# A change to a kernel

A Trainium2 kernel in raw Bass. Each change is traced through the code before it is run; then its result is given, and at the end why.

## The inputs

From the reference program:

~~~python
kernel_name = 'mk_adaln_attn_ffn_d1_seqx_r8_5a3939'
~~~

The reference program's inputs, by name, type and shape:

~~~text
x: float32 [32, 32, 512]
itok_B_0_30: int32 [32]
itok_B_0_7: int32 [32]
L0_cond_weights: float32 [32, 32, 32]
L0_attn_wq: float32 [512, 512]
L0_attn_wk: float32 [512, 512]
L0_attn_wv: float32 [512, 512]
L0_attn_wo: float32 [512, 512]
L0_cond2_W: float32 [512, 512]
L0_cond2_Wr: float32 [8, 512]
L0_cond2_A: float32 [8, 16, 512]
L0_cond2_B: float32 [8, 512, 16]
L0_ffn_up: float32 [16, 32, 128]
L0_ffn_down: float32 [16, 128, 32]
L0_ffn_perm: int32 [512]
~~~

## The kernel

This version passes the check below. Parts that the changes do not touch are left out, as marked.

~~~python
from contextlib import ExitStack
import numpy as np
import concourse.bass as bass
from concourse import mybir
F32 = mybir.dt.float32
F32R = mybir.dt.float32r
I32 = mybir.dt.int32
U32 = mybir.dt.uint32
BF16 = mybir.dt.bfloat16
ALU = mybir.AluOpType
ACT = mybir.ActivationFunctionType
AX_X = mybir.AxisListType.X
P = 128
B, T, D = 32, 32, 512
NH, HD = 32, 16
E, R = 8, 16
FH, FD, FM = 16, 32, 128
LANG_BIAS, SCALING = 5.0, 2.0
KC = D // P
TILES = B * T // P
BT = P // T
GT = 2
G = TILES // GT
# ... lines 24 to 30 stand in the diff
_W = 0
for _name, _n in [("ident", P), ("cos", T), ("sin", T), ("causal", T), ("head", HG), ("seq", BT),
                  ("pos", 1), ("expert", E), ("expert16", E)]:
# ... lines 34 to 36 left out
def constants():
# ... lines 38 to 47 left out
    put("sin", np.where((p % HD < HD // 2)[:, None], -np.sin(by_row), np.sin(by_row)))
    put("causal", np.where(np.arange(T)[None] <= (p % T)[:, None], 0.0, MASKED))
    put("head", (p // HD % HG)[:, None] == np.arange(HG)[None])
    put("seq", (p // T)[:, None] == np.arange(BT)[None])
    put("pos", (p % T)[:, None])
# ... lines 53 to 59 stand in the diff
            return ctx.enter_context(nc.sbuf_tensor(name, shape, dt))
        def sem(name):
            return ctx.enter_context(nc.semaphore(name))
        WT = {n: sb(f"{n}T", [P, 2, KC, D], F32R) for n in ("wq", "wk", "wv", "wo", "w2")}
        aT = sb("aT", [P, 2, KC, P], F32R)
# ... lines 65 to 71 stand in the diff
        xs = sb("xs", [P, XS, GT, D])
        wg = sb("wg", [P, TILES, T])
        wbd = sb("wbd", [P, GT, BT, T])
        xc = sb("xc", [P, 2, KC, N], F32R)
        qr = sb("qr", [P, KC, N])
        kr = sb("kr", [P, KC, N])
        rot = sb("rot", [P, 2, N])
        kbd = sb("kbd", [P, GT, KC, BT, HG * T])
        vz = sb("vz", [P, GT, NH // 2, 3 * HD])
# ... lines 81 to 92 stand in the diff
        act0, act1 = (act[:, r, :, :, :].rearrange("p a b n -> p (a b n)") for r in range(2))
        pbd0 = pbd[:, 0, :, :, :].rearrange("p b c d -> p (b c d)")
        raw = {"wq": rows_of(pbd0), "wk": rows_of(act0), "wv": rows_of(act1), "wo": rows_of(act0)}
# ... lines 96 to 109 stand in the diff
            return 4 * g + i if g else min(i + 1, 3)
        def pT(i):
            return pr[:, (i - 1) % 5, :, :]
        act_flat = act[:, 0, :, :, :].rearrange("p a b n -> p (a b n)")
        lg = act_flat[0:E, 0:N]
# ... lines 115 to 118 left out
        def cut(*shape):
            n = int(np.prod(shape))
            v = small[:, _s[0]:_s[0] + n]
            _s[0] += n
            return v if len(shape) == 1 else v.rearrange("p (a b) -> p a b", a=shape[0])
        mx, sm = cut(4, NH // 2), cut(4, NH // 2)
        langf = cut(TILES)
        bias = cut(TILES, E)
        unused = cut(G)
# ... lines 128 to 134 stand in the diff
        ident = con("ident")
        BANKS = {"A": 2, "S": 2, "F": 4}
        rings = {r: [ctx.enter_context(nc.psum_tensor(f"ps_{r}{i}", [P, 512], F32)) for i in range(n)]
                 for r, n in BANKS.items()}
        full = {r: [sem(f"{r}{i}_full") for i in range(n)] for r, n in BANKS.items()}
        free = {r: [sem(f"{r}{i}_free") for i in range(n)] for r, n in BANKS.items()}
        def A(g, k):
            return "A", 8 * g + k
        def S_scores(g, i):
            return "S", 4 * g + 2 * max(0, g - 1) + i
        def S_down(g, h):
            return "S", 4 * min(g + 2, G) + 2 * g + h
        F_AT = {}
        def f_fill(*names):
            for name in names:
# ... lines 150 to 166 stand in the diff
            return A(G, t) if g == G - 1 else Fi(g, "PV", t)
        def prep(name, k=0):
            return Fi(name, k)
# ... lines 170 to 177 left out
        COND, Q, K_, V = 0, 2, 4, 6
        def bank(item):
            r, n = item
            return rings[r][n % BANKS[r]]
        def wait_free(eng, item):
            r, n = item
            if n >= BANKS[r]:
                eng.wait_ge(free[r][n % BANKS[r]], n // BANKS[r])
        def wait_full(eng, item):
            r, n = item
            eng.wait_ge(full[r][n % BANKS[r]], n // BANKS[r] + 1)
        def wait_read(eng, item):
            r, n = item
            eng.wait_ge(free[r][n % BANKS[r]], n // BANKS[r] + 1)
# ... lines 192 to 203 left out
        def wait_pv(eng, n):
            tile, c = n // 4, n % 4
            if c == 3:
                wait_full(eng, PVi(tile // GT, tile % GT))
            else:
                eng.wait_ge(pv_done, 3 * tile + c + 1)
        def s_full(item):
            return full[item[0]][item[1] % BANKS[item[0]]]
        def s_free(item):
            return free[item[0]][item[1] % BANKS[item[0]]]
        d_x = [sem(f"d_x{g}") for g in range(G)]
# ... lines 215 to 221 stand in the diff
        idx_ready = sem("idx_ready")
        setup = sem("setup")
# ... lines 224 to 230 stand in the diff
        kbd_v, kbd_p, scored = sem("kbd_v"), sem("kbd_p"), sem("scored")
        maxed, exped = sem("maxed"), sem("exped")
        mask_ready = sem("mask_ready")
# ... lines 234 to 252 stand in the diff
            wq_rows = wq.rearrange("(c p) k -> p c k", p=P)
            sp.dma_start(raw["wq"][:, 0:2, :], wq_rows[:, 0:2, :]).then_inc(d_w["wq"], 16)
            load_x(0)
            sp.dma_start(raw["wq"][:, 2:4, :], wq_rows[:, 2:4, :]).then_inc(d_wq2, 16)
            sp.wait_ge(d_wg, 16 * GT)
            load_w("wk")
            load_w("wv")
            sp.wait_ge(d_seq, 16)
            sp.dma_start(rows, seq_rows).then_inc(d_rows, 16)
            load_x(1)
            sp.wait_ge(d_rows, 16)
            sp.dma_start(wg[:, GT:TILES, :],
                         rows.rearrange("(t b) (c d) -> (b c) t d", b=BT, c=T)[:, GT:TILES, :]).then_inc(d_wgs, 16)
            wait_w(sp, "wk")
            load_w("wo")
# ... lines 268 to 291 stand in the diff
            pool.memset(pbd[:, 1, :, :, :], 0.0).then_inc(pbd_zero, 1)
            def cond_rows(t):
                pool.indirect_dma_start(out=wg[:, t, :], out_offset=None,
                                        in_=wcond.rearrange("s c d -> (s c) d"),
                                        in_offset=bass.IndirectOffsetOnAxis(ap=idx[:, t:t + 1], axis=0)
                                        ).then_inc(d_wg, 16)
            def cond_seqs():
                pool.indirect_dma_start(out=seq_rows, out_offset=None,
                                        in_=wcond.rearrange("s c d -> s (c d)"),
                                        in_offset=bass.IndirectOffsetOnAxis(
                                            ap=ids[0:B, 2, 0:1].bitcast(U32), axis=0)
                                        ).then_inc(d_seq, 16)
            def perm_rows():
                for c in range(KC):
                    pool.indirect_dma_start(out=raw_w2b[c], out_offset=None, in_=w2b,
                                            in_offset=bass.IndirectOffsetOnAxis(
                                                ap=permc[:, c:c + 1].bitcast(U32), axis=0)
                                            ).then_inc(d_w["w2b"], 16)
            def rope(g, i):
# ... lines 311 to 313 left out
                pool.tensor_tensor(rv, rv, con("sin").unsqueeze(1).to_broadcast([P, 2 * N // T, T]),
                                   ALU.mult).then_inc(rot_sin, 1)
                pool.wait_ge(rot_sin, ropes_to(g, i))
                wait_read(pool, A(g, (Q, K_)[i // 2] + i % 2))
                pool.tensor_tensor(dst, dst, rv, ALU.add).then_inc(roped, 1)
            def k_blocks(g, t, c):
# ... lines 320 to 326 left out
                pool.tensor_tensor(
# ... lines 328 to 330 left out
                    ALU.mult).then_inc(kbd_p, 1)
            def wo_los():
                for h in range(2):
                    rows = slice(2 * h, 2 * h + 2)
# ... lines 335 to 340 stand in the diff
                pool.tensor_tensor(pr[:, i, :, :], pr[:, i, :, :],
                                   mx[:, i, :].unsqueeze(2).to_broadcast([P, NH // 2, T]),
                                   ALU.mult).then_inc(normed, 1)
# ... lines 344 to 349 left out
            pool.wait_ge(d_w["wk"], 16)
# ... lines 351 to 356 left out
            wait_w(pool, "wq")
            pool.memset(pbd[:, 0, :, :, :], 0.0).then_inc(pbd_zero, 1)
            for g in range(G):
# ... lines 360 to 367 left out
                if g + 1 < G:
                    for i in range(1, 4):
                        rope(g + 1, i)
# ... lines 371 to 376 stand in the diff
                pe.matmul(dst, hi_l, hi_r, start=start, stop=False, skip_group_check=skip)
                pe.matmul(dst, hi_l, lo_r, start=False, stop=False, skip_group_check=skip)
                return pe.matmul(dst, lo_l, hi_r, start=False, stop=stop, skip_group_check=skip)
            def prep_w2(k):
                it = prep("w2", k)
                wait_free(pe, it)
                for c in range(KC):
                    last = pe.transpose(bank(it)[:, P * c:P * c + P], raw_w2b[c][:, P * k:P * k + P], ident)
                last.then_inc(s_full(it), 1)
            def prep_b():
                it = prep("b")
                wait_free(pe, it)
                for c in range(KC):
                    last = pe.transpose(bank(it)[:, P * c:P * c + P], raw_w2b[c][:, D:WB], ident)
                last.then_inc(s_full(it), 1)
            def cond(g, t):
# ... lines 393 to 396 left out
                for c in range(KC):
                    last = pe.matmul(bank(it)[:, P * c:P * c + P], xs[:, g % XS, t, P * c:P * c + P],
                                     wbd[:, t, :, :], start=True, stop=True)
                last.then_inc(s_full(it), 1)
            def qk(g, name, first, i):
                W = WT[name]
                if name == "wq" and i == 0:
                    for t in range(GT):
                        wait_read(pe, A(g, COND + t))
                it = A(g, first + i)
                wait_free(pe, it)
                for h in range(2):
                    c = 2 * i + h
                    for k in range(KC):
                        if g == 0 and c == 0 and k % 2 == 0:
                            wait_w(pe, name, k // 2 + 1)
                        last = mm3(bank(it)[:, N * h:N * h + N],
# ... lines 414 to 416 left out
            def v(g, t):
                it = A(g, V + t)
                wait_free(pe, it)
                W = WT["wv"]
                for k in range(KC):
                    last = mm3(bank(it)[:, :], xc[:, 0, k, P * t:P * t + P], xc[:, 1, k, P * t:P * t + P],
                               W[:, 0, k, :], W[:, 1, k, :], k == 0, k == KC - 1)
                last.then_inc(s_full(it), 1)
            def scores(g, t):
# ... lines 426 to 433 left out
                for c in range(KC):
                    wait_kbd(pe, g, t, c)
                    for b in range(BT):
                        at = P * t + T * b
                        for r in range(2):
                            rows = slice(P // 2 * r, P // 2 * r + P // 2)
                            last = pe.matmul(bank(its[r])[T * b:T * b + T, P * c:P * c + P],
                                             qr[rows, c, at:at + T], kbd[rows, t, c, b, :], start=False, stop=True,
                                             skip_group_check=True)
                            if c == KC - 1 and b == BT - 1:
                                last.then_inc(s_full(its[r]), 1)
                    if c < KC - 1:
                        last.then_inc(scored, 1)
            def pv(g, t, c):
                it = PVi(g, t)
                if c == 0:
                    wait_free(pe, it)
                    wait_read(pe, A(g, V + t))
                n = 8 * g + 4 * t + c
                pe.wait_ge(pbd_a, n // 2 + 1)
                for e in range(2):
                    for j in range(4):
                        last = pe.matmul(bank(it)[32 * j:32 * j + 32, P * c:P * c + P],
                                         vz[:, t, 4 * c + j, HD * e:HD * e + 2 * HD],
# ... lines 458 to 494 stand in the diff
                wait_read(pe, Fi(g, "LR"))
                for t in range(GT):
                    last = pe.transpose(bank(it)[:, E * t:E * t + E], lg[:, P * t:P * t + P], ident[0:E, 0:E])
                last.then_inc(s_full(it), 1)
            def turn_gates(g):
# ... lines 500 to 502 left out
                for t in range(GT):
                    last = pe.transpose(bank(it)[:, P * t:P * t + P],
                                        gex[:, t, :, :].rearrange("p e r -> p (e r)"), ident)
                last.then_inc(s_full(it), 1)
            def experts_base(g, c):
# ... lines 508 to 510 left out
                W, h = WT["w2"], c % 2
# ... lines 512 to 514 left out
            def experts_lora(g, i):
                it = Fi(g, "W", i)
                pe.wait_ge(hg_ready, g + 1)
                for h in range(2):
                    c = 2 * i + h
                    last = mm3(bank(it)[:, N * h:N * h + N], bT[:, 0, P * c:P * c + P], bT[:, 1, P * c:P * c + P],
                               hg[:, 0, :], hg[:, 1, :], False, h == 1, skip=True)
                last.then_inc(s_full(it), 1)
            def ffn_up(g, r):
                wait_read(pe, Fi(g, "W", r))
                for c in (2 * r, 2 * r + 1):
                    for j in range(4):
# ... lines 527 to 529 left out
                        at = slice(FD * j, FD * j + FD)
                        last = pe.matmul(bank(it)[:, N * (c % 2):N * (c % 2) + N], upw[at, c, :], x2[at, c, :],
                                         start=True, stop=True)
                        if c % 2:
                            last.then_inc(s_full(it), 1)
            def ffn_down(g, c):
                it = S_down(g, c // 2)
                if c % 2 == 0:
                    wait_free(pe, it)
                    for j in range(4):
                        wait_read(pe, Fi(g, "UP", c // 2, j))
                for j in range(4):
                    last = pe.matmul(bank(it)[32 * j:32 * j + 32, N * (c % 2):N * (c % 2) + N],
                                     dn[:, 4 * c + j, :], act[:, c // 2, j, c % 2, :],
# ... lines 544 to 562 stand in the diff
            pe.wait_ge(d_cst, 16)
            keep_busy(20)
            cond(0, 0)
# ... lines 566 to 571 left out
            pe.wait_ge(d_w["w2b"], 16 * KC)
# ... lines 573 to 575 left out
            wait_w(pe, "wv")
# ... lines 577 to 582 left out
            for g in range(G):
                more = g + 1 < G
                if g:
# ... lines 586 to 592 stand in the diff
                    turn_logits(g - 1)
                scores(g, 1)
                if g:
# ... lines 596 to 606 left out
                if g == 0:
# ... lines 608 to 619 left out
                    wait_w(pe, "wo")
                elif more:
# ... lines 622 to 628 left out
                    for c in range(KC):
                        pv(g, 0, c)
                    ffn_down(g - 1, 2)
                    ffn_down(g - 1, 3)
# ... lines 633 to 640 stand in the diff
                    pv(g, 0, 1)
                    ffn_up(g - 1, 1)
                    ffn_down(g - 1, 0)
# ... lines 644 to 671 stand in the diff
            for c in range(1, KC):
                experts_base(G - 1, c)
            turn_gates(G - 1)
            experts_lora(G - 1, 0)
            experts_lora(G - 1, 1)
            ffn_up(G - 1, 0)
# ... lines 678 to 686 stand in the diff
                return sc.activation(dst, src, ACT.Copy)
            def w_his(name, src, dst, landed):
                for h, got in enumerate(landed):
                    if got is not None:
                        sc.wait_ge(got, 16)
                    rows = slice(KC // len(landed) * h, KC // len(landed) * h + KC // len(landed))
                    copy(dst[:, 0, rows, :], src[:, rows, :]).then_inc(w_hi, 1)
            def blocks(g):
                sc.wait_ge(d_wgs, 16)
                wait_full(sc, A(g - 1, COND + 1))
# ... lines 697 to 700 left out
            def turned_hi(it, dst):
                wait_full(sc, it)
                copy(dst, bank(it)[:, :]).then_inc(prep_hi, 1)
            def cond_hi(g, t):
                it = A(g, COND + t)
                wait_full(sc, it)
                copy(xc[:, 0, :, P * t:P * t + P], bank(it)[:, :].rearrange("p (c n) -> p c n", c=KC)
                     ).then_inc(xc_hi, 1)
            def v_out(g, t):
                it = A(g, V + t)
                if g == 0 and t == 0:
                    sc.wait_ge(vz_zero, 1)
                if g:
                    wait_full(sc, PVi(g - 1, t))
                wait_full(sc, it)
                dst = vz[:, t, :, :].rearrange("p q (s f) -> p q s f", f=HD)[:, :, 0:3:2, :]
                copy(dst, bank(it)[:, :].rearrange("p (q s f) -> p q s f", s=2, f=HD)).then_inc(s_free(it), 1)
# ... lines 718 to 726 left out
            def h_out(g):
                it = Fi(g, "LH")
                wait_full(sc, it)
                copy(hs, bank(it)[:, 0:N]).then_inc(s_free(it), 1)
            def probs_block(g, t, i):
                n = 4 * g + 2 * t + i
                sc.wait_ge(turned, n + 1)
                if n >= 2:
                    wait_pv(sc, 2 * (n - 2) + 1)
                else:
                    sc.wait_ge(pbd_zero, 2)
                for b in range(BT):
                    at = slice(T * b, T * b + T)
                    last = copy(pbd[at, i, :, b, :], pT(2 * t + i)[at, :, :])
                last.then_inc(pbd_a, 1)
            def split_hi(it, dst, s):
                wait_full(sc, it)
                copy(dst, bank(it)[:, :].rearrange("p (c n) -> p c n", n=dst.shape[-1])).then_inc(s, 1)
            def gelu(g, r):
                for j in range(4):
                    it = Fi(g, "UP", r, j)
                    wait_full(sc, it)
                    if g and j == 0:
                        wait_full(sc, S_down(g - 1, r))
                    sc.activation(act[:, r, j, :, :], bank(it)[:, :].rearrange("p (h n) -> p h n", h=2), ACT.Gelu
                                  ).then_inc(s_free(it), 1)
            def x2_out(g):
                for i in range(2):
                    it = Fi(g, "W", i)
                    wait_full(sc, it)
# ... lines 757 to 767 stand in the diff
            cond_hi(0, 0)
            cond_hi(0, 1)
            w_his("wk", raw["wk"], WT["wk"], (d_w["wk"], None))
            w_his("wv", raw["wv"], WT["wv"], (d_w["wv"], None))
# ... lines 772 to 783 left out
            w_his("a", raw_a, aT, (d_w["a"],))
            w_his("r", raw_r, rT, (d_w["r"],))
            for g in range(G):
                more = g + 1 < G
                if g:
# ... lines 789 to 795 stand in the diff
                    exp(g, 1)
                    gate_exp(g - 1)
                else:
                    probs_block(0, 0, 0)
                    probs_block(0, 0, 1)
# ... lines 801 to 805 left out
                if g:
                    probs_block(g, 0, 0)
                    gelu(g - 1, 0)
# ... lines 809 to 832 stand in the diff
            x2_out(G - 1)
            gelu(G - 1, 0)
            gelu(G - 1, 1)
            y_out(G - 1, 0)
            y_out(G - 1, 1)
        @block.vector
        def _(ve):
            steps = [0]
            def step(ins):
                steps[0] += 1
                ins.then_inc(setup, 1)
                ve.wait_ge(setup, steps[0])
            def split_lo(it, hi, lo, s_hi, n_hi):
                ve.wait_ge(s_hi, n_hi)
                src = bank(it)[:, 0:hi.free_size()]
                if len(hi.shape) == 3:
                    src = src.rearrange("p (c n) -> p c n", n=hi.shape[-1])
                wait_full(ve, it)
                ve.tensor_tensor(lo, src, hi.bitcast(F32), ALU.subtract).then_inc(s_free(it), 1)
            def w_los(name, src, dst, n, halves=(0, 1)):
                for h in halves[:n]:
                    rows = slice(KC // n * h, KC // n * h + KC // n)
                    ve.wait_ge(w_hi, W_AT[name] + h + 1)
                    ve.tensor_tensor(dst[:, 1, rows, :], src[:, rows, :], dst[:, 0, rows, :].bitcast(F32),
                                     ALU.subtract).then_inc(w_lo, 1)
            def w2_los(*ks):
# ... lines 859 to 869 stand in the diff
            def blocks(g):
                ve.wait_ge(*((d_wgs, 16) if g else (d_wg, 16 * GT)))
                if g:
                    wait_full(ve, A(g - 1, COND + 1))
# ... lines 874 to 877 left out
            def rope(g, i):
# ... lines 879 to 887 left out
                half = HD // 2
# ... lines 889 to 891 left out
                ve.tensor_tensor(dst, src.rearrange("p (c d) -> p c d", d=T),
                                 con("cos").unsqueeze(1).to_broadcast([P, 2 * N // T, T]), ALU.mult
                                 ).then_inc(s_free(it), 1)
                if (g, i) == (0, 3):
                    rv = rot_of(g, i).rearrange("p c (b d) -> p (c b) d", d=T)
                    ve.wait_ge(rot_v, 1)
                    ve.tensor_tensor(rv, rv, con("sin").unsqueeze(1).to_broadcast([P, 2 * N // T, T]),
                                     ALU.mult).then_inc(rot_v, 1)
# ... lines 900 to 902 left out
            def k_blocks(g, t, c):
# ... lines 904 to 910 left out
                ve.tensor_tensor(
# ... lines 912 to 914 left out
                    ALU.mult).then_inc(kbd_v, 1)
            def max_shift(g, i):
# ... lines 917 to 922 left out
                ve.tensor_tensor(pr[:, i, :, :], src, mx[:, i, :].unsqueeze(2).to_broadcast([P, NH // 2, T]),
                                 ALU.subtract).then_inc(s_free(it), 1)
            def sums(g, i):
                n = 4 * g + i
                ve.wait_ge(exped, n + 1)
                ve.tensor_reduce(sm[:, i, :], pr[:, i, :, :], AX_X, ALU.add).then_inc(summed, 1)
# ... lines 929 to 934 left out
                ve.transpose(pT(i), pr[:, i, :, :]).then_inc(turned, 1)
            def o_lo(g, t):
# ... lines 937 to 950 stand in the diff
                ve.tensor_copy(lg, bank(it)[0:E, 0:N]).then_inc(s_free(it), 1)
            gsteps = [0]
# ... lines 953 to 956 left out
            def gates_top(g):
# ... lines 958 to 963 left out
                ve.tensor_tensor(L, bank(it)[:, 0:GT * E].rearrange("p (t e) -> p t e", t=GT),
                                 bias[:, GT * g:GT * g + GT, :], ALU.add).then_inc(s_free(it), 1)
# ... lines 966 to 976 left out
                ve.tensor_tensor(e2, m2, m1, ALU.subtract).then_inc(gap, 1)
            def gates_out(g):
# ... lines 979 to 987 left out
                ve.tensor_scalar(gex, cand.unsqueeze(3).to_broadcast([P, GT, E, R]), SCALING, None,
                                 ALU.mult).then_inc(gex_ready, 1)
            def gate_h(g):
                it = Fi(g, "GTR")
                wait_full(ve, it)
                wait_read(ve, Fi(g, "LH"))
                ve.tensor_tensor(hgf, bank(it)[:, 0:N], hs, ALU.mult).then_inc(s_free(it), 1)
                wait_read(ve, it)
# ... lines 996 to 1009 stand in the diff
            step(ve.tensor_copy(langf, ids[:, 1, :]))
            step(ve.tensor_tensor(bias, con("expert").unsqueeze(1).to_broadcast([P, TILES, E]),
                                  langf.unsqueeze(2).to_broadcast([P, TILES, E]), ALU.is_equal))
            step(ve.tensor_scalar(bias, bias, LANG_BIAS, None, ALU.mult))
# ... lines 1014 to 1020 stand in the diff
            cond_lo(0, 0)
            cond_lo(0, 1)
            w_los("wk", raw["wk"], WT["wk"], 2)
# ... lines 1024 to 1043 left out
            for g in range(G):
                more = g + 1 < G
                if g:
# ... lines 1047 to 1053 stand in the diff
                    logits_out(g - 1)
                    gates_top(g - 1)
                    max_shift(g, 2)
# ... lines 1057 to 1081 left out
                if g == 0:
# ... lines 1083 to 1091 left out
                    w_los("a", raw_a, aT, 1)
                    w_los("r", raw_r, rT, 1)
                else:
                    if g + 2 < G:
# ... lines 1096 to 1140 stand in the diff
    of_seq = np.broadcast_to(a["itok_B_0_30"][np.arange(P) % B][:, None], (P, TILES))
    a["ids"] = np.stack([a["itok_B_0_30"][seq_at], a["itok_B_0_7"][seq_at], of_seq], axis=1)
    for n in ("L0_attn_wq", "L0_attn_wk"):
# ... lines 1144 to 1152 left out
def kernel(**inputs):
# ... lines 1154 to 1157 left out
    arrays, args = {}, []
    def give(name, a):
        a = np.ascontiguousarray(a)
        arrays[name] = a
        args.append(nc.dram_tensor(name, a.shape, mybir.dt.from_np(a.dtype), kind="ExternalInput").ap())
    given = laid_out(inputs)
# ... lines 1164 to 1172 stand in the diff
~~~

## The check

Each version is built for the chip and then run in the instruction-level simulator with its race detector on. The run must end, and the outputs must be finite and agree with the reference within bounds. A version can fail by a data race, a semaphore race, a deadlock, NaN or inf, wrong values, a read of memory that it has not written, or a refusal by the build. The simulator fills memory that was never written with NaN and refuses most reads of bytes that still belong to an earlier tile. The race detector takes semaphore waits and drains, with what follows from them, as order. Queue order serves between TensorE's matmuls and transposes, except in the row-tile case below; on another engine it does not order a compute instruction's write after an earlier compute instruction's read, whatever the distance. It also counts as data races, when nothing orders them, two engines on one PSUM bank and 32-partition quadrant, reads included; two matmuls from different row tiles of one tiling mode into one bank and quadrant; and two Pool instructions in which different Q7 cores both read or both write the same 16 partitions, the cores being counted from each operand's start partition. A wait on an engine's compute instruction covers its earlier compute instructions. Most reads of SBUF or PSUM bytes last written under another tensor's name are refused, padding included.

## Change 1, to the kernel above

~~~diff
--- before.py
+++ after.py
@@ -24,7 +24,7 @@
 N = GT * P
 HC = P // HD
 HG = HC // 2
-XS = 3
+XS = 2
 MASKED = -1.0e30
 NEVER = -3.0e38
 _AT = {}
@@ -53,7 +53,7 @@
     put("expert", np.arange(E)[None])
     put("expert16", np.arange(E)[None] + 16)
     return c
-def build(nc, x, who, wcond, wq, wk, wv, wo, w2b, wr, wa, up, down, perm, consts, cols, rows, out):
+def build(nc, x, xT, who, wcond, wq, wk, wv, wo, w2b, wr, wa, up, down, perm, consts, rows, out):
     ctx = ExitStack()
     with ctx:
         def sb(name, shape, dt=F32):
@@ -65,7 +65,6 @@
         rT = sb("rT", [P, 2, KC, E], F32R)
         bT = sb("bT", [P, 2, D], F32R)
         dn = sb("dn", [P, FH, FD])
-        unperm = sb("unperm", [P, KC, D], F32R)
         cst = sb("cst", [P, CW])
         mask_b = sb("mask_b", [P, T], BF16)
         ident_b = sb("ident_b", [P, P], BF16)
@@ -81,12 +80,15 @@
         pr = sb("pr", [P, 5, NH // 2, T])
         pbd = sb("pbd", [P, 2, NH // 2, BT, T])
         x1 = sb("x1", [P, 2, KC, N], F32R)
-        y2 = sb("y2", [P, 2, KC, N], F32R)
+        xt = sb("xt", [P, 2, KC, N])
+        hg = sb("hg", [P, 2, N], F32R)
+        y = sb("y", [P, KC, N])
         x2 = sb("x2", [P, KC, N])
         act = sb("act", [P, 2, 4, 2, N])
         small = sb("small", [P, 348])
         idx = sb("idx", [P, TILES], U32)
         permc = sb("permc", [P, KC], I32)
+        row_at = sb("row_at", [P, G, KC], U32)
         upw = sb("upw", [P, KC, FM])
         def rows_of(tile):
             return tile.rearrange("p (c k) -> p c k", c=KC)
@@ -96,14 +98,12 @@
         rot_odd = x2[:, 2:4, :]
         kbd1 = kbd[:, 1, :, :, :].rearrange("p c b k -> p (c b k)")
         WB = D + P
-        raw_w2b = [xs[:, 2, :, :].rearrange("p c d -> p (c d)")[:, 0:WB]] + [kbd1[:, WB * c:WB * c + WB]
+        raw_w2b = [xt[:, 1, :, :].rearrange("p c n -> p (c n)")[:, 0:WB]] + [kbd1[:, WB * c:WB * c + WB]
                                                                             for c in range(KC - 1)]
         raw_a = rows_of(x2[:, 0:2, :].rearrange("p a n -> p (a n)"))
         seq_rows = kr[0:B, :, :].rearrange("p c n -> p (c n)")
-        col_no = act1[:, 0:D]
-        raw_r = rows_of(act1[:, D:D + KC * E])
-        attn = x1
-        hg = y2[:, :, 0, :]
+        raw_r = rows_of(act1[:, 0:KC * E])
+        attn = xc
         def rot_of(g, i):
             return rot_odd if g == 0 and i % 2 else rot[:, :, :]
         def ropes_to(g, i):
@@ -128,7 +128,6 @@
         L, eq, cand, oh1, oh2 = (cut(GT, E) for _ in range(5))
         L2 = cut(GT, E)
         m1, m2, i1, e2, g1, g2 = (cut(GT) for _ in range(6))
-        permf = cut(KC)
         ids = sb("ids", [P, 3, TILES], I32)
         def con(name):
             return cst[:, _AT[name][0]:_AT[name][1]]
@@ -150,17 +149,15 @@
                 F_AT[name] = len(F_AT)
         f_fill(("w2", 0), ("w2", 1), ("w2", 2), ("b", 0), ("w2", 3))
         def f_ffn(g):
-            f_fill((g, "XT", 1), (g, "LR"), (g, "LH"), (g, "W", 0), (g, "LT"), (g, "W", 1), (g, "GTR"))
+            f_fill((g, "LR"), (g, "LH"), (g, "W", 0), (g, "LT"), (g, "W", 1), (g, "GTR"))
             f_fill(*((g, "UP", r, j) for r in range(2) for j in range(4)))
-        f_fill((0, "PV", 0), (0, "PV", 1), (0, "WO", 0), (0, "WO", 1), (0, "XT", 0))
+        f_fill((0, "PV", 0), (0, "PV", 1), (0, "WO", 0), (0, "WO", 1))
         for _g in range(1, G - 1):
             f_ffn(_g - 1)
-            f_fill((_g, "PV", 0), (_g, "PV", 1), (_g - 1, "UN", 0), (_g - 1, "UN", 1), (_g, "WO", 0),
-                   (_g, "WO", 1), (_g, "XT", 0))
+            f_fill((_g, "PV", 0), (_g, "PV", 1), (_g, "WO", 0), (_g, "WO", 1))
         f_ffn(G - 2)
-        f_fill((G - 1, "WO", 0), (G - 2, "UN", 0), (G - 1, "XT", 0), (G - 2, "UN", 1), (G - 1, "WO", 1))
+        f_fill((G - 1, "WO", 0), (G - 1, "WO", 1))
         f_ffn(G - 1)
-        f_fill((G - 1, "UN", 0), (G - 1, "UN", 1))
         def Fi(*name):
             return "F", F_AT[name]
         def PVi(g, t):
@@ -215,7 +212,9 @@
         d_cst, d_ids, d_permc = sem("d_cst"), sem("d_ids"), sem("d_permc")
         d_w = {n: sem(f"d_{n}") for n in ("wq", "wk", "wv", "wo", "w2b", "a", "r")}
         d_seq, d_rows = sem("d_seq"), sem("d_rows")
-        d_wq2, d_cols = sem("d_wq2"), sem("d_cols")
+        d_wq2 = sem("d_wq2")
+        d_xt = [sem(f"d_xt{g}") for g in range(G)]
+        d_x1 = [sem(f"d_x1_{g}") for g in range(G)]
         d_up, d_dn, d_wg, d_wgs = sem("d_up"), sem("d_dn"), sem("d_wg"), sem("d_wgs")
         w_hi, w_lo, wo_lo = sem("w_hi"), sem("w_lo"), sem("wo_lo")
         d_out = [sem(f"d_out{g}") for g in range(G)]
@@ -224,7 +223,7 @@
         wbd_ready = sem("wbd_ready")
         vz_zero = sem("vz_zero")
         prep_hi = sem("prep_hi")
-        unperm_ready = sem("unperm_ready")
+        rows_ready = sem("rows_ready")
         xc_hi = sem("xc_hi")
         rot_shuf, rot_sin, roped = sem("rot_shuf"), sem("rot_sin"), sem("roped")
         rot_v, roped_v = sem("rot_v"), sem("roped_v")
@@ -234,19 +233,21 @@
         summed, recip, normed, turned = sem("summed"), sem("recip"), sem("normed"), sem("turned")
         pbd_zero, pbd_a, pv_done = sem("pbd_zero"), sem("pbd_a"), sem("pv_done")
         o_hi = sem("o_hi")
-        x1_hi = sem("x1_hi")
+        x1_hi, x1_low = sem("x1_hi"), sem("x1_low")
         gstep, gex_ready = sem("gstep"), sem("gex_ready")
         gap, gexp = sem("gap"), sem("gexp")
         hg_hi, hg_ready = sem("hg_hi"), sem("hg_ready")
-        y_hi = sem("y_hi")
+        y_ready = sem("y_ready")
         x_d = x.rearrange("(g t b) c d -> g (b c) t d", g=G, t=GT)
-        out_d = out.rearrange("(g t b) c d -> g (b c) t d", g=G, t=GT)
+        out_d = out.rearrange("(g c p) n -> g p c n", g=G, p=P)
         w_d = {"wq": wq, "wk": wk, "wv": wv, "wo": wo}
         block = ctx.enter_context(nc.Block())
         @block.sync
         def _(sp):
             def load_x(g):
                 sp.dma_start(xs[:, g % XS, :, :], x_d[g]).then_inc(d_x[g], 16)
+            def load_xt(g):
+                sp.dma_start(xt[:, g % 2, :, :], xT[g]).then_inc(d_xt[g], 16)
             def load_w(name):
                 sp.dma_start(raw[name], w_d[name].rearrange("(c p) k -> p c k", p=P)).then_inc(d_w[name], 16)
             sp.dma_start(cst[:, :], consts).then_inc(d_cst, 16)
@@ -268,24 +269,26 @@
             sp.dma_start(raw_a, wa.rearrange("(c p) k -> p c k", p=P)).then_inc(d_w["a"], 16)
             sp.dma_start(upw[:, :, :], up).then_inc(d_up, 16)
             sp.dma_start(dn[:, :, :], down).then_inc(d_dn, 16)
+            wait_full(sp, A(0, COND + 1))
+            load_x(2)
+            load_xt(0)
             wait_w(sp, "wv")
-            sp.dma_start(col_no, cols).then_inc(d_cols, 16)
             with nc.allow_non_contiguous_dma(reason="the router's eight columns, once"):
                 sp.dma_start(raw_r, wr.rearrange("(c p) k -> p c k", p=P)).then_inc(d_w["r"], 16)
             wait_full(sp, prep("w2", KC - 1))
-            load_x(2)
+            load_xt(1)
+            wait_full(sp, A(1, COND + 1))
+            load_x(3)
             for g in range(G):
-                for t in range(GT):
-                    wait_read(sp, Fi(g, "UN", t))
-                    if g == G - 1:
-                        sp.dma_start(out_d[g, :, t, :], xs[:, g % XS, t, :]).then_inc(d_out[g], 16)
-                if g < G - 1:
-                    sp.dma_start(out_d[g], xs[:, g % XS, :, :]).then_inc(d_out[g], 16)
-                if g + XS < G:
-                    sp.wait_ge(d_out[g], 16)
-                    load_x(g + XS)
+                for i in range(2):
+                    wait_read(sp, Fi(g, "WO", i))
+                sp.dma_start(out_d[g], xt[:, g % 2, :, :]).then_inc(d_x1[g], 16)
+                if g + 2 < G:
+                    sp.wait_ge(d_x1[g], 16)
+                    sp.wait_ge(x1_low, 2 * g + 2)
+                    load_xt(g + 2)
             for g in range(G):
-                sp.wait_ge(d_out[g], 16 * GT if g == G - 1 else 16)
+                sp.wait_ge(d_out[g], 16 * KC)
         @block.gpsimd
         def _(pool):
             pool.memset(vz[:, :, :, :], 0.0).then_inc(vz_zero, 1)
@@ -335,6 +338,15 @@
                     pool.wait_ge(w_hi, W_AT["wo"] + h + 1)
                     pool.tensor_tensor(WT["wo"][:, 1, rows, :], raw["wo"][:, rows, :],
                                        WT["wo"][:, 0, rows, :].bitcast(F32), ALU.subtract).then_inc(wo_lo, 1)
+            def add_rows(g):
+                pool.wait_ge(rows_ready, G)
+                pool.wait_ge(d_x1[g], 16)
+                for c in range(KC):
+                    pool.wait_ge(y_ready, 2 * g + c // 2 + 1)
+                    pool.indirect_dma_start(out=out, out_offset=bass.IndirectOffsetOnAxis(
+                                                ap=row_at[:, g, c:c + 1], axis=0),
+                                            in_=y[:, c, :], in_offset=None, compute_op=ALU.add
+                                            ).then_inc(d_out[g], 16)
             def norm(g, i):
                 n = 4 * g + i
                 pool.wait_ge(recip, n + 1)
@@ -371,6 +383,9 @@
                     for t in range(GT):
                         k_blocks(g + 1, t, 1)
                         k_blocks(g + 1, t, 3)
+                if g:
+                    add_rows(g - 1)
+            add_rows(G - 1)
         @block.tensor
         def _(pe):
             def mm3(dst, hi_l, lo_l, hi_r, lo_r, start, stop, skip=False):
@@ -458,37 +473,31 @@
                                          pbd[:, c // 2, HC * (c % 2) + 2 * j + e, :, :],
                                          start=(e == 0), stop=(e == 1), skip_group_check=True)
                 last.then_inc(pv_done if c < KC - 1 else s_full(it), 1)
-            def wo_proj(g, t):
-                it = Fi(g, "WO", t)
+            def wo_proj(g, i):
+                it = Fi(g, "WO", i)
                 wait_free(pe, it)
-                wait_read(pe, PVi(g, t))
+                for t in range(GT):
+                    wait_read(pe, PVi(g, t))
                 W, o = WT["wo"], attn
-                for k in range(KC):
-                    last = mm3(bank(it)[:, :], o[:, 0, k, P * t:P * t + P], o[:, 1, k, P * t:P * t + P],
-                               W[:, 0, k, :], W[:, 1, k, :], k == 0, k == KC - 1)
-                last.then_inc(s_full(it), 1)
-            def turn_x1(g, t):
-                it = Fi(g, "XT", t)
-                wait_free(pe, it)
-                wait_read(pe, Fi(g, "WO", t))
-                for c in range(KC):
-                    last = pe.transpose(bank(it)[:, P * c:P * c + P], xs[:, g % XS, t, P * c:P * c + P], ident)
+                for h in range(2):
+                    c = 2 * i + h
+                    for k in range(KC):
+                        last = mm3(bank(it)[:, N * h:N * h + N],
+                                   W[:, 0, k, P * c:P * c + P], W[:, 1, k, P * c:P * c + P],
+                                   o[:, 0, k, :], o[:, 1, k, :], k == 0, k == KC - 1)
                 last.then_inc(s_full(it), 1)
             def lora_down(g):
-                it = Fi(g, "LR")
-                wait_free(pe, it)
-                for t in range(GT):
-                    wait_read(pe, Fi(g, "XT", t))
-                for k in range(KC):
-                    last = mm3(bank(it)[0:E, 0:N], rT[:, 0, k, :], rT[:, 1, k, :],
-                               x1[:, 0, k, :], x1[:, 1, k, :], k == 0, k == KC - 1)
-                last.then_inc(s_full(it), 1)
-                it = Fi(g, "LH")
-                wait_free(pe, it)
-                for k in range(KC):
-                    last = mm3(bank(it)[:, 0:N], aT[:, 0, k, :], aT[:, 1, k, :], x1[:, 0, k, :], x1[:, 1, k, :],
-                               k == 0, k == KC - 1)
-                last.then_inc(s_full(it), 1)
+                lr, lh = Fi(g, "LR"), Fi(g, "LH")
+                wait_free(pe, lr)
+                wait_free(pe, lh)
+                for i in range(2):
+                    pe.wait_ge(x1_low, 2 * g + i + 1)
+                    for it, m, w in ((lr, E, rT), (lh, P, aT)):
+                        for k in (2 * i, 2 * i + 1):
+                            last = mm3(bank(it)[0:m, 0:N], w[:, 0, k, :], w[:, 1, k, :],
+                                       x1[:, 0, k, :], x1[:, 1, k, :], k == 0, k == KC - 1)
+                        if i == 1:
+                            last.then_inc(s_full(it), 1)
             def turn_logits(g):
                 it = Fi(g, "LT")
                 wait_free(pe, it)
@@ -544,19 +553,6 @@
                                      start=True, stop=True)
                 if c % 2:
                     last.then_inc(s_full(it), 1)
-            def unpermute(g, t, halves=(0, 1)):
-                it = Fi(g, "UN", t)
-                for i in halves:
-                    if i == 0:
-                        wait_free(pe, it)
-                    wait_read(pe, S_down(g, i))
-                    for c in (2 * i, 2 * i + 1):
-                        for part in range(2):
-                            last = pe.matmul(bank(it)[:, :], y2[:, part, c, P * t:P * t + P], unperm[:, c, :],
-                                             start=(c == 0 and part == 0), stop=(c == KC - 1 and part == 1),
-                                             skip_group_check=True)
-                    if i == 1:
-                        last.then_inc(s_full(it), 1)
             def keep_busy(n):
                 for _ in range(n):
                     pe.matmul(rings["S"][0][:, 0:P], ident, ident, start=True, stop=True)
@@ -586,7 +582,6 @@
                     if more:
                         cond(g + 1, 0)
                         cond(g + 1, 1)
-                    turn_x1(g - 1, 1)
                     scores(g, 0)
                     lora_down(g - 1)
                     experts_base(g - 1, 0)
@@ -633,8 +628,6 @@
                     v(g + 1, 1)
                     for c in range(KC):
                         pv(g, 1, c)
-                    unpermute(g - 1, 0)
-                    unpermute(g - 1, 1)
                 else:
                     ffn_up(g - 1, 0)
                     pv(g, 0, 0)
@@ -644,28 +637,18 @@
                     ffn_down(g - 1, 1)
                     pv(g, 0, 2)
                     pv(g, 0, 3)
+                    for c in range(KC):
+                        pv(g, 1, c)
                     ffn_down(g - 1, 2)
                     ffn_down(g - 1, 3)
                 wo_proj(g, 0)
-                if not more:
-                    pv(g, 1, 0)
-                    pv(g, 1, 1)
-                    unpermute(g - 1, 0)
-                    turn_x1(g, 0)
-                    pv(g, 1, 2)
-                    pv(g, 1, 3)
-                    unpermute(g - 1, 1)
                 wo_proj(g, 1)
-                if more:
-                    turn_x1(g, 0)
                 if g == 0:
                     wait_read(pe, prep("w2", KC - 1))
                     wait_read(pe, prep("b"))
                     wait_w(pe, "r", 1)
-                    pe.wait_ge(unperm_ready, KC)
                     pe.wait_ge(d_up, 16)
                     pe.wait_ge(d_dn, 16)
-            turn_x1(G - 1, 1)
             lora_down(G - 1)
             experts_base(G - 1, 0)
             turn_logits(G - 1)
@@ -678,9 +661,6 @@
             ffn_up(G - 1, 1)
             for c in range(KC):
                 ffn_down(G - 1, c)
-            for half in range(2):
-                for t in range(GT):
-                    unpermute(G - 1, t, (half,))
         @block.scalar
         def _(sc):
             def copy(dst, src):
@@ -757,11 +737,19 @@
                     copy(x2[:, 2 * i:2 * i + 2, :], bank(it)[:, :].rearrange("p (c n) -> p c n", n=N)
                          ).then_inc(s_free(it), 1)
             def y_out(g, i):
-                split_hi(S_down(g, i), y2[:, 0, 2 * i:2 * i + 2, :], y_hi)
+                it = S_down(g, i)
+                wait_full(sc, it)
+                if g:
+                    sc.wait_ge(d_out[g - 1], 16 * KC)
+                copy(y[:, 2 * i:2 * i + 2, :], bank(it)[:, :].rearrange("p (c n) -> p c n", n=N)
+                     ).then_inc(y_ready, 1)
             def o_out(g, t):
+                if g + 1 < G:
+                    wait_full(sc, A(g + 1, V + t))
                 split_hi(PVi(g, t), attn[:, 0, :, P * t:P * t + P], o_hi)
-            def x1_out(g, t):
-                split_hi(Fi(g, "XT", t), x1[:, 0, :, P * t:P * t + P], x1_hi)
+            def x1_out(g, i):
+                wait_read(sc, Fi(g, "WO", i))
+                copy(x1[:, 0, 2 * i:2 * i + 2, :], xt[:, g % 2, 2 * i:2 * i + 2, :]).then_inc(x1_hi, 1)
             sc.dma_start(ids[:, :, :], who).then_inc(d_ids, 16)
             sc.dma_start(permc[:, :], perm).then_inc(d_permc, 16)
             w_his("wq", raw["wq"], WT["wq"], (d_w["wq"], d_wq2))
@@ -789,7 +777,6 @@
                     if more:
                         cond_hi(g + 1, 0)
                         cond_hi(g + 1, 1)
-                    x1_out(g - 1, 1)
                 if g:
                     exp(g, 0)
                     h_out(g - 1)
@@ -809,24 +796,24 @@
                     probs_block(g, 0, 1)
                     gelu(g - 1, 1)
                     y_out(g - 1, 0)
-                if more:
-                    probs_block(g, 1, 0)
-                o_out(g, 0)
-                if more:
+                probs_block(g, 1, 0)
+                if more and g:
+                    o_out(g, 0)
                     v_out(g + 1, 0)
-                if g:
                     y_out(g - 1, 1)
-                if not more:
-                    probs_block(g, 1, 0)
+                elif more:
+                    v_out(g + 1, 0)
+                    o_out(g, 0)
+                else:
+                    o_out(g, 0)
                 probs_block(g, 1, 1)
                 if more:
                     v_out(g + 1, 1)
-                else:
-                    x1_out(g, 0)
                 o_out(g, 1)
-                if more:
-                    x1_out(g, 0)
-            x1_out(G - 1, 1)
+                if not more:
+                    y_out(g - 1, 1)
+                x1_out(g, 0)
+                x1_out(g, 1)
             h_out(G - 1)
             gate_exp(G - 1)
             gelu_table(G - 1)
@@ -859,11 +846,6 @@
                 for k in ks:
                     split_lo(prep("w2", k), WT["w2"][:, 0, k, :], WT["w2"][:, 1, k, :], prep_hi,
                              k + 1 if k < KC - 1 else KC + 1)
-            def unpermuter():
-                ve.wait_ge(d_cols, 16)
-                for c in range(KC):
-                    ve.tensor_scalar(unperm[:, c, :], col_no, permf[:, c:c + 1], None, ALU.is_equal
-                                     ).then_inc(unperm_ready, 1)
             def cond_lo(g, t):
                 at = slice(P * t, P * t + P)
                 split_lo(A(g, COND + t), xc[:, 0, :, at], xc[:, 1, :, at], xc_hi, GT * g + t + 1)
@@ -937,14 +919,18 @@
                 at = slice(P * t, P * t + P)
                 o = attn
                 split_lo(PVi(g, t), o[:, 0, :, at], o[:, 1, :, at], o_hi, GT * g + t + 1)
-            def add_x(g, t):
-                it = Fi(g, "WO", t)
+            def add_x(g, i):
+                it = Fi(g, "WO", i)
+                half = xt[:, g % 2, 2 * i:2 * i + 2, :]
                 wait_full(ve, it)
-                ve.tensor_tensor(xs[:, g % XS, t, :], bank(it)[:, :], xs[:, g % XS, t, :], ALU.add
+                ve.wait_ge(d_xt[g], 16)
+                ve.tensor_tensor(half, bank(it)[:, :].rearrange("p (c n) -> p c n", n=N), half, ALU.add
                                  ).then_inc(s_free(it), 1)
-            def x1_lo(g, t):
-                at = slice(P * t, P * t + P)
-                split_lo(Fi(g, "XT", t), x1[:, 0, :, at], x1[:, 1, :, at], x1_hi, GT * g + t + 1)
+            def x1_lo(g, i):
+                at = slice(2 * i, 2 * i + 2)
+                ve.wait_ge(x1_hi, 2 * g + i + 1)
+                ve.tensor_tensor(x1[:, 1, at, :], xt[:, g % 2, at, :], x1[:, 0, at, :].bitcast(F32), ALU.subtract
+                                 ).then_inc(x1_low, 1)
             def logits_out(g):
                 it = Fi(g, "LR")
                 wait_full(ve, it)
@@ -996,14 +982,6 @@
                 ve.tensor_copy(hg[:, 0, :], hgf).then_inc(hg_hi, 1)
                 ve.wait_ge(hg_hi, g + 1)
                 ve.tensor_tensor(hg[:, 1, :], hgf, hg[:, 0, :].bitcast(F32), ALU.subtract).then_inc(hg_ready, 1)
-            def y_lo(g, i):
-                at = slice(2 * i, 2 * i + 2)
-                split_lo(S_down(g, i), y2[:, 0, at, :], y2[:, 1, at, :], y_hi, 2 * g + i + 1)
-            def add_ffn(g, t):
-                it = Fi(g, "UN", t)
-                wait_full(ve, it)
-                ve.tensor_tensor(xs[:, g % XS, t, :], bank(it)[:, :], xs[:, g % XS, t, :], ALU.add
-                                 ).then_inc(s_free(it), 1)
             ve.wait_ge(d_ids, 16)
             ve.wait_ge(d_cst, 16)
             ve.tensor_scalar(idx[:, :], ids[:, 0, :], float(T), con("pos"), ALU.mult, ALU.add).then_inc(idx_ready, 1)
@@ -1014,7 +992,9 @@
             ve.tensor_copy(mask_b[:, :], con("causal")).then_inc(mask_ready, 1)
             ve.tensor_copy(ident_b[:, :], ident).then_inc(mask_ready, 1)
             ve.wait_ge(d_permc, 16)
-            step(ve.tensor_copy(permf, permc[:, :]))
+            for g in range(G):
+                ve.tensor_scalar(row_at[:, g, :], permc[:, :], 1.0, float(D * g), ALU.mult, ALU.add
+                                 ).then_inc(rows_ready, 1)
             w_los("wq", raw["wq"], WT["wq"], 2, (0,))
             blocks(0)
             w_los("wq", raw["wq"], WT["wq"], 2, (1,))
@@ -1047,7 +1027,6 @@
                     if more:
                         cond_lo(g + 1, 0)
                         cond_lo(g + 1, 1)
-                    x1_lo(g - 1, 1)
                 if g:
                     max_shift(g, 0)
                     max_shift(g, 1)
@@ -1096,45 +1075,25 @@
                         blocks(g + 2)
                     if more:
                         rope(g + 1, 2)
-                    y_lo(g - 1, 0)
                     if more:
                         rope(g + 1, 3)
                         for t in range(GT):
                             k_blocks(g + 1, t, 0)
                             k_blocks(g + 1, t, 2)
                     o_lo(g, 0)
-                    y_lo(g - 1, 1)
-                    if more:
-                        o_lo(g, 1)
-                if more:
-                    if g:
-                        add_ffn(g - 1, 0)
-                        add_ffn(g - 1, 1)
-                    add_x(g, 0)
-                    add_x(g, 1)
-                    x1_lo(g, 0)
-                    if g == 0:
-                        unpermuter()
-                else:
-                    add_x(g, 0)
-                    add_ffn(g - 1, 0)
-                    x1_lo(g, 0)
                     o_lo(g, 1)
-                    add_ffn(g - 1, 1)
-                    add_x(g, 1)
-            x1_lo(G - 1, 1)
+                for i in range(2):
+                    add_x(g, i)
+                    x1_lo(g, i)
             logits_out(G - 1)
             gates_top(G - 1)
             gates_out(G - 1)
             gate_h(G - 1)
-            y_lo(G - 1, 0)
-            y_lo(G - 1, 1)
-            add_ffn(G - 1, 0)
-            add_ffn(G - 1, 1)
-_INS = ["x", "ids", "L0_cond_weights", "L0_attn_wq", "L0_attn_wk", "L0_attn_wv", "L0_attn_wo", "w2b",
+_INS = ["x", "xT", "ids", "L0_cond_weights", "L0_attn_wq", "L0_attn_wk", "L0_attn_wv", "L0_attn_wo", "w2b",
         "L0_cond2_Wr", "L0_cond2_A", "L0_ffn_up", "L0_ffn_down", "L0_ffn_perm"]
 def laid_out(inputs):
     a = {n: np.asarray(inputs[n]) for n in inputs}
+    a["xT"] = a["x"].reshape(G, N, KC, P).transpose(0, 3, 2, 1)
     heads = np.array([(16 * r + 4 * c + h) * HD + d for c in range(KC) for r in range(2) for h in range(HG)
                       for d in range(HD)])
     seq_at = (BT * np.arange(TILES)[None] + (np.arange(P) // T)[:, None])
@@ -1164,9 +1123,8 @@
     for name in _INS:
         give(f"in_{name}", given[name])
     give("constants", constants())
-    give("columns", np.broadcast_to(np.arange(D, dtype=np.float32), (P, D)))
     args.append(nc.dram_tensor("rows", (B, T * T), F32, kind="Internal").ap())
-    args.append(nc.dram_tensor("out_0", (B, T, D), F32, kind="ExternalOutput").ap())
+    args.append(nc.dram_tensor("out_0", (G * D, N), F32, kind="ExternalOutput").ap())
     build(nc, *args)
     r = _run(nc, [arrays], core_ids=[0])
-    return r.results[0]["out_0"]
+    return np.ascontiguousarray(np.asarray(r.results[0]["out_0"]).reshape(G, D, N).transpose(0, 2, 1).reshape(B, T, D))
~~~

### Trace

1. Hunks in order.
- `XS` goes from 3 to 2. `build` takes `xT` and drops `cols`.
- `unperm` and `y2` go; `xt`, `hg`, `y` and `row_at` arrive. `raw_w2b[0]` moves to `xt[:, 1]`, `raw_r` to the head of `act1`, and `attn` becomes `xc`. `permf` goes.
- The F ring list loses XT and UN.
- Semaphores `d_xt`, `d_x1`, `rows_ready`, `x1_low` and `y_ready` are new; `y_hi`, `d_cols` and `unperm_ready` go.
- SP loads `xt`, stores it to `out_d`, and reloads slots. Pool gets `add_rows`.
- PE: `wo_proj` becomes feature-major, `lora_down` interleaves two banks, `turn_x1` and `unpermute` go.
- ACT: `y_out`, `o_out` and `x1_out` change, with a new call order. DVE: `add_x` and `x1_lo` change; `y_lo`, `add_ffn` and `unpermuter` go.
- The host lays out `xT` and un-transposes `out_0`.

2. Layout. TILES = 8, GT = 2, G = 4, N = 256. `xT` reshapes to (4,256,4,128) and transposes to (G, P, KC, N), so `xT[g]` fits `xt[:, g % 2, :, :]`. Token n = 128t + p in both `x_d` and `xT`. `out_d` is `(g c p) n`, and the host maps it back to (G, N, D). The layout agrees.

3. `raw_w2b[0]` needs 640 words and `xt[:, 1]` has 1024. Could `load_xt(1)` overwrite it early? It follows `wait_full(sp, prep("w2", KC - 1))`; the ring list puts `("b", 0)` before `("w2", 3)`, and a wait on a PE instruction covers the earlier ones. Safe.

4. xs slots: `load_x(2)` waits for `A(0, COND + 1)` full and `load_x(3)` for `A(1, COND + 1)`. With `turn_x1` and both additions into xs gone, `cond` is the only printed reader left. These waits cover slots 0 and 1.

5. attn is xc. `o_out(g, t)` writes part 0, columns 128t, which `v(g+1, t)` reads. It first does `wait_full(sc, A(g + 1, V + t))`, and the Q and K matmuls precede V on PE by the ring order. `o_lo` waits `o_hi`, so it inherits this. For g = 3 the PV(3) full wait covers `wo_proj(2)`, issued earlier on PE. `cond_hi(g+1)` waits for a cond issued after `wo_proj(g-1)`. The g = 0 PE order is left out. No race shows here.

6. wo_proj: `mm3(..., W[:, 0, k, P*c..], ..., o[:, 0, k, :], ...)` gives 128 features by 256 tokens. Half 0 finishes before half 1 starts with `start`, so clearing the bank's bits loses nothing; as the Trainium skill's PSUM page says, only bits are cleared. `add_x(g, i)` releases the bank.

7. lora_down: LR and LH are different F items, adjacent in the list, so they sit in different banks of 4. Each group opens with k = 0 and closes with k = 3. The wait `x1_low >= 2g + i + 1` matches one increment per `x1_lo`. `x1_out` waits for the WO read, and `x1_lo` waits for `x1_hi`.

8. xt reuse: `load_xt(2)` waits `d_x1[0] >= 16` and `x1_low >= 2`. The store and both DVE reads are then over, and the ACT reads too through `x1_hi`. This closes.

9. Output adds: `row_at` is perm + 512g, below 2048 and exact in fp32. Indices are unique within one DMA because they come from a permutation. The DMA page's warning about an accumulate beside another access is met for group g by `pool.wait_ge(d_x1[g], 16)`. The four adds name different rows. Four increments of 16 meet the 64 that is waited for.

10. The removed blocks took releases with them. `y_lo` called `split_lo(S_down(g, i), ...)`, which ends in `.then_inc(s_free(it), 1)`. The new `y_out` reads the same bank and ends in `.then_inc(y_ready, 1)` only. Is S_down released anywhere else? `add_rows` reads `y`, waits `y_ready` and increments `d_out`. No printed line increments `s_free` for an S_down item.

11. Does anything still count those releases? `wait_free` demands `free[r][n % 2] >= n // 2` for ring S. Item numbers:
- scores(0): 0–3; scores(1): 4–7; down(0): 8, 9.
- scores(2): 8 + 2 + i = 10–13; down(1): 4·3 + 2 = 14, 15.
- scores(3): 16–19; down(2): 20, 21; down(3): 4·4 + 6 = 22, 23.

12. First trips. `ffn_down(0, 0)` has item 8, bank 0, and needs free >= 4. Items 0, 2, 4 and 6 each give one in `max_shift`, so it passes. Item 9 passes alike.

13. Middle trip, g = 2. `ffn_down(1, 0)` has item 14 and its printed `wait_free(pe, it)` needs free[S][0] >= 7. Releases available are items 0, 2, 4, 6, 10 and 12, which makes 6; item 8 never gives one. The next release on that bank would be item 16, from scores(3), which PE issues one iteration later, behind this wait. PE therefore stops for ever.

14. The stop may come sooner. If the left-out head of `scores` calls `wait_free`, item 10 needs 5 with only 4 given. Its lines are not printed, but step 13 stands without them. If instead those scores proceeded unguarded, the same bank could be written too early; the hang at item 14 would still follow.

15. Is it masked by other waits? ACT's `y_out(1, 0)` waits for item 14 full, which never comes. Pool's `add_rows(1)` waits for `y_ready`, and SP's last waits need `d_out[1] >= 64`. All end behind PE.

16. Other order checks: `y_out(g)` waits `d_out[g-1] >= 64` before overwriting `y`, and Pool issues `add_rows(g-1)` after its rope and k_blocks work, so that wait adds no printed cycle of its own.

17. Weighing: the lost S-ring release is certain on every schedule. A detector treating the indirect adds coarsely on `out` is only a possible earlier race. The forecast is a hang on the S ring, at the latest at `ffn_down(1, 0)`.

Verdict before the run: it deadlocks (chance of passing: 3 in 100).

### Result

The version deadlocked.

~~~text
DeadlockException: Deadlock detected!
simulate(): machine quiescent with 34 timeline(s) still parked — deadlock:
  core 0 I-1444: parked on SemWait { wait: SyncWait { sync_type: semaphore, id: 110, ant_name: Some("S0_free"), wait_mode: sem_ge_imm, wait_value: Some(5), wait_reg: None }, receive_overhead_ns: 29 }
  core 0 I-259: parked on SemWait { wait: SyncWait { sync_type: semaphore, id: 171, ant_name: Some("recip"), wait_mode: sem_ge_imm, wait_value: Some(9), wait_reg: None }, receive_overhead_ns: 35 }
  core 0 I-2635: parked on SemWait { wait: SyncWait { sync_type: semaphore, id: 110, ant_name: Some("S0_free"), wait_mode: sem_ge_imm, wait_value: Some(6), wait_reg: None }, receive_overhead_ns: 8 }
[cut]
~~~

## Trying a fix

Steps 10 to 14 found this. Ring S lacks the release that `y_lo` gave. The cut message parks I-1444 on `S0_free` at 5, which is item 10's count, and I-2635 at 6, which is item 12's. `recip` at 9 likely follows. `y_out` must release its bank.

~~~diff
--- before.py
+++ after.py
@@ -238,5 +238,4 @@
         gap, gexp = sem("gap"), sem("gexp")
         hg_hi, hg_ready = sem("hg_hi"), sem("hg_ready")
-        y_ready = sem("y_ready")
         x_d = x.rearrange("(g t b) c d -> g (b c) t d", g=G, t=GT)
         out_d = out.rearrange("(g c p) n -> g p c n", g=G, p=P)
@@ -343,5 +342,5 @@
                 pool.wait_ge(d_x1[g], 16)
                 for c in range(KC):
-                    pool.wait_ge(y_ready, 2 * g + c // 2 + 1)
+                    wait_read(pool, S_down(g, c // 2))
                     pool.indirect_dma_start(out=out, out_offset=bass.IndirectOffsetOnAxis(
                                                 ap=row_at[:, g, c:c + 1], axis=0),
@@ -743,5 +742,5 @@
                     sc.wait_ge(d_out[g - 1], 16 * KC)
                 copy(y[:, 2 * i:2 * i + 2, :], bank(it)[:, :].rearrange("p (c n) -> p c n", n=N)
-                     ).then_inc(y_ready, 1)
+                     ).then_inc(s_free(it), 1)
             def o_out(g, t):
                 if g + 1 < G:
~~~

The copy that reads the S bank now releases it, so items 8, 9, 14, 15, 20 and 21 supply the missing counts. `wait_read` gives Pool the same completion of the `y` half, and `y_ready` is no longer needed. The S ring and the `y` handshake should close. The main risk was hidden by the hang: an indirect add may be taken as touching all of `out`, beside another group's plain store or another add. Chance of passing: 66 in 100.

The patched version passed the check.

The patch cures the fault: the run, not made on a chip, confirms that the S ring advances and that Pool may wait on the bank's release. The feared race over the adds on `out` did not show. Only the needless `y_ready` goes. The try's "at 6, which is item 12's" is false: PE, in order, cannot wait there while item 10 is parked. The 6 fits a `wait_read` of item 10, 10 // 2 + 1, likely on another engine.

## Why change 1 failed

The deciding rule is the code's ring count: `wait_free` asks for `n // BANKS[r]` releases, so each item must give one, whoever reads it last. Before the change `split_lo` protected these lines, since every use of it ended in an increment of `s_free(it)`. A chip would be harmed too: the debugging page of the Trainium skill lists unsatisfiable semaphore waits as a cause of hangs. Not run on a chip.

The trace in hindsight. Steps 10 and 11 hold. Step 13 is false in "Releases available are items 0, 2, 4, 6, 10 and 12, which makes 6": the parked wait for 5 shows that the count never passed 4, so items 10 and 12 were never released. The stop comes before item 14, likely at item 10.

Step 14 gave that earlier stop with the right numbers, 5 needed and 4 given, but as a condition on the left-out head of `scores`. The result likely settles it. Step 17's possible race over the indirect adds on `out` did not appear in the patched version, which keeps those adds and passes in the simulator.

To carry over. When the last reader of a ring bank is replaced, check that the new reader still makes the release that the removed one made. Then number the ring items and compare releases with the next `wait_free` on that bank, across every user of the ring.
